# A change to a kernel

A Trainium2 kernel in raw Bass. Each change is traced through the code before it is run; then its result is given, and at the end why.

## The inputs

From the reference program:

~~~python
kernel_name = 'mk_conv_preact_d2_conv_nchw768_r2_ae757d'
~~~

The reference program's inputs, by name, type and shape:

~~~text
x: float32 [8, 384, 32, 32]
L0_conv_w_qkv: float32 [1152, 384]
L0_conv_w_proj: float32 [384, 384]
L0_conv_b_proj: float32 [384]
L1_conv_proj_w: float32 [384, 384, 3, 3]
L1_conv_proj_b: float32 [384]
L1_conv_off_w: float32 [18, 384, 3, 3]
L1_conv_off_b: float32 [18]
L1_conv_mask_w: float32 [9, 384, 3, 3]
L1_conv_mask_b: float32 [9]
L1_conv_gamma: float32 [384]
L1_conv_beta: float32 [384]
~~~

## The kernel

This version passes the check below. Parts that the changes do not touch are left out, as marked.

~~~python
import concourse.bass as bass
from concourse import mybir
from contextlib import ExitStack
import numpy as np
BATCH, CH, HW, PIX = 8, 384, 32, 1024
PART = 128
CT = CH // PART
HEADS, HD = 8, 48
PAIRS = HEADS // 2
HEAD_B = 64
PAIR_ROWS = HEAD_B + HD
QK_COLS = PAIR_ROWS + 1
# ... lines 13 to 20 left out
GRID_ROWS = list(range(POS_CH, LO_ROW)) + list(range(LO_ROW + POS_CH, LO_ROW + POS_CH + POS_CH + 1 - (LO_ROW - POS_CH)))
CONV_TILES = PART // LO_ROW
HALF = 512
QT = PIX // PART
TILE_ROWS = HW // QT
# ... lines 26 to 30 left out
P_BUFS, LAG = 4, 3
PAD = HW + 2
STEPS = HEADS * QT
UNITS = 2 * TAPS
# ... lines 35 to 49 left out
def row_windows(u, reach):
    half, _, ky = unit(u)
# ... lines 52 to 55 left out
def made(u, reach):
    out = []
    for g in range(BOX_X):
        x0, x1 = column_window(u, g, reach)
        rows = row_windows(u, reach)
        if reach == NEAR_OFF:
            first, second, third = rows
            groups = [[first, third], [second]]
# ... lines 64 to 69 left out
        for group in groups:
            segs, o = [], 0
            for r, lo, hi in group:
                segs.append((r, lo, hi, o))
                o += (hi - lo) * (x1 - x0)
            out.append((g, x0, x1, segs, o))
# ... lines 76 to 83 left out
    return divmod(u * per_unit(reach) + c + ring(reach), per_unit(reach))
GROUPS_AT, SHIFT_AT = 18, 20
STATS_AT = {4 + 2 * n: n for n in range(2 * CT)}
NORM_AT = {24: 0, 32: 1, 40: 2}
TRANSPOSE_AT = {38: ("oT", 0, 0), 39: ("oT", 0, 1), 54: ("oT", 1, 0), 55: ("oT", 1, 1), 61: ("oT", 2, 0)}
BIAS_AT = {12: (0,), 13: (1,), 14: (2,)}
Y_AT, Y_STATS_AT = TAPS + 1, TAPS + 2
READERS = {"v": "AD", "qk": "AD", "max": "D", "maxT": "A", "gn": "D", "oT": "AD", "proj": "D", "comb": "AD",
           "pos": "A", "mask": "D", "reach": "D", "hx": "A", "hy": "D"}
QK = [("qk", i, w, h) for i in range(PAIRS) for w in range(2) for h in range(2)]
MAXIMA = [("max", i, n) for i in range(PAIRS) for n in range(4 * QT)]
DRAIN = QK[0:LAG + 1]
GN_FILL = QK[LAG + 1:LAG + 3]
V_BANKS = (2, 0, 1, 3, 4, 5, 3, 4)
V_PRODUCTS = 3 * CT
def slot_fills():
    samples, convs, maxima, made = [[] for _ in range(UNITS)], [[] for _ in range(UNITS)], list(MAXIMA), list(QK[LAG + 3:])
    convs[0] = made[:2]
    made = made[2:]
    due = []
    for u in range(1, UNITS):
        samples[u], maxima = maxima[:4], maxima[4:]
        convs[u], due = due, []
        convs[u] += made[:2]
        made = made[2:]
        count = 2 if u < 5 else 4
        convs[u] += maxima[:count]
        maxima = maxima[count:]
        due = [("maxT", n[1]) for n in samples[u] + convs[u] if n[0] == "max" and n[2] == 4 * QT - 1]
    if maxima or made or due != [("maxT", PAIRS - 1)]:
        raise ValueError("all chunks must have a slot")
    return samples, convs
SAMPLE_FILL, CONV_FILL = slot_fills()
LAST_MAX = [u for i in range(2) for u in range(UNITS) if MAXIMA[(i + 1) * 4 * QT - 1] in SAMPLE_FILL[u] + CONV_FILL[u]]
ALONE_AT = {1: 1, LAST_MAX[0]: 2, LAST_MAX[1]: 3}
def beside(u, start):
    fills = CONV_FILL[u] if start else []
    if u + 2 >= UNITS:
        return fills
# ... lines 123 to 147 stand in the diff
    out += [("comb",), ("pos", 0), ("reach",), ("mask", 0), ("pos", 1), ("mask", 1)]
    return with_readers(out)
def tap_chunks(reach, start):
    out = [(("hx", 0, g), "A", 1) for g in range(BOX_X)]
    out += [(("hy", 0, c), "D", weight(reach)) for c in range(ring(reach))]
    for u in range(UNITS):
        for c in range(per_unit(reach)):
            if start and c < len(SAMPLE_FILL[u]):
                out += with_readers([SAMPLE_FILL[u][c]])
            nu, nc = ahead(u, c, reach)
            if nu < UNITS:
                if nc < BOX_X:
                    out.append((("hx", nu, nc), "A", 1))
                out.append((("hy", nu, nc), "D", weight(reach)))
        out += with_readers(beside(u, start))
    if start:
# ... lines 164 to 172 stand in the diff
class Section:
    def __init__(self, chunks, before, batch=0, banks=2):
        self.banks = banks
        self.chunks, self.follows, self.start = chunks, bool(before), len(before)
        self.index = {n: g for g, (n, _, _) in enumerate(chunks)}
        self.base = {w: batch * reads(PER_BATCH, w) + reads(before, w) for w in "FAD"}
    def at(self, name, who):
        return self.base[who] + reads(self.chunks[:self.index[name] + 1], who)
    def bank(self, name):
        return (self.start + self.index[name]) % self.banks
    def replaced(self, name):
        g = self.index[name] - self.banks
        if g >= 0:
            return [(w, self.base[w] + reads(self.chunks[:g + 1], w)) for w in self.chunks[g][1]]
# ... lines 187 to 202 stand in the diff
PER_P = UNITS * CT
PER_HATS, PER_SPLIT_HATS = UNITS, UNITS - 1
BOTH = HEAD_B + LO_ROW + TAPS
def build(nc, x, wqk, wv, wp, wd, wc, bias_p, bias_c, bias_d, gamma, beta, c16, grid, c32, out, x1_d, y_d):
    fp32, fp16, bf16 = mybir.dt.float32, mybir.dt.float16, mybir.dt.bfloat16
    ALU, ACT, AX = mybir.AluOpType, mybir.ActivationFunctionType, mybir.AxisListType
    ctx = ExitStack()
    with ctx:
        def sb(name, shape, dt):
            return ctx.enter_context(nc.sbuf_tensor(name, shape, dt))
        def sem(name):
            return ctx.enter_context(nc.semaphore(name))
        X1 = sb("X1", [128, CT, PIX], fp32)
        XA = sb("XA", [128, CT, 2, PIX], fp16)
        XB = sb("XB", [128, 2, CT, PIX], fp16)
        XP = sb("XP", [128, 2, CT, PAD, PAD], fp16)
        QK4 = sb("QK4", [128, 4, PAIRS, PIX], fp16)
        QH, QL, KH, KL = [QK4[:, n, :, :] for n in range(4)]
        QZ = sb("QZ", [128, 2, 2, PIX], fp16)
        VS = sb("VS", [128, QT, HEADS, VCOL + 1], fp16)
        P32 = sb("P32", [128, P_BUFS, PIX], fp32)
        PL = sb("PL", [128, P_BUFS, PIX], fp16)
        TAPW = CT * CH
        WALL = sb("WALL", [128, (2 * TAPS + 2) * TAPW], fp16)
        WQK = sb("WQK", [128, 2, CT, 2 * PAIRS, QK_COLS], fp16)
        WP = sb("WP", [128, 2, CT, CH], fp16)
        WC = sb("WC", [128, CT * TAPS, 2 * OFF_CH], fp16)
        SEL = sb("SEL", [128, 2 * TAPS + BOX_Y + BOX_X + 1, 128], fp16)
        C32 = sb("C32", [128, 128 + 128 + HEAD_B + 4], fp32)
        BIAS = sb("BIAS", [128, 4, CT], fp32)
        CBIAS = sb("CBIAS", [128, 2], fp32)
        MXP = sb("MXP", [128, 2, 2 * QT, 2], fp32)
        MX = sb("MX", [128, 2 * QT], fp32)
        MR = sb("MR", [2 * QT, 128], fp16)
        ORS = sb("ORS", [128, QT], fp32)
        ST6 = sb("ST6", [128, 6, 6], fp32)
        MV = sb("MV", [128, 2], fp32)
        GM = sb("GM", [128, 8], fp32)
        BST = sb("BST", [128, CT, 2 * BATCH, 6], fp32)
# ... lines 242 to 258 left out
        ON = XP[:, :, :, :, :].rearrange("p a t h w -> p (a t h w)")[:, 0:2 * CT * PIX].bitcast(fp32) \
            .rearrange("p (q c) -> p q c", q=QT)
# ... lines 261 to 275 left out
        O = [R6[:, 4 + n, 0:QT * (HD + 1)].rearrange("p (q d) -> p q d", q=QT) for n in range(2)]
# ... lines 277 to 306 left out
        p_low_dve = sem("p_low_dve")
        p_low_pool = sem("p_low_pool")
# ... lines 309 to 349 left out
        for t in range(CT):
            n = 2 * PAIRS * 2 * HD
            dst = [[WQK[:, hl, t, :, half * HEAD_B:half * HEAD_B + HD] for hl in range(2)] for half in range(2)]
            pieces.append((wqk[:, t * n:(t + 1) * n], n, dst))
        pieces.append((wv, TAPW, [[WALL[:, WVO + hl * TAPW:WVO + (hl + 1) * TAPW] for hl in range(2)]]))
        pieces.append((wp, TAPW, [[WP[:, hl, :, :].rearrange("p t n -> p (t n)") for hl in range(2)]]))
        pieces.append((wc, CT * TAPS * OFF_CH, [[WC[:, :, hl * OFF_CH:(hl + 1) * OFF_CH] for hl in range(2)]]))
        START_PIECES = CT + 1
        for n in range(TAPS):
            pieces.append((wd[:, n * TAPW:(n + 1) * TAPW], TAPW,
# ... lines 360 to 374 left out
        FINAL = [BATCH - 1] + list(range(BATCH - 1))
# ... lines 376 to 383 left out
        START_NAMES = [n for n, _, _ in START]
# ... lines 385 to 398 left out
            return {NEAR_OFF: near, MAX_OFF: far}
        def by_reach(eng, far, taps):
            with eng.If(far < 1):
                taps(NEAR_OFF)
            with eng.Else():
                taps(MAX_OFF)
        block = ctx.enter_context(nc.Block())
        @block.sync
        def _(sp):
            def load_x(b):
                sp.dma_start(X1F, x[bass.ds(b, 1), :, :].rearrange("a p n -> (a p) n")).then_inc(x_in, 16)
            def load_next(b):
                sp.dma_start(XR.rearrange("p t n -> p (t n)"),
                             x[bass.ds(b, 1), :, :].rearrange("a p n -> (a p) n")).then_inc(xa_in, 16)
            def maxima_row(i):
                for hd in range(2):
                    sp.dma_start(QH[hd * HEAD_B + MAX_ROW:hd * HEAD_B + MAX_ROW + 1, i, :],
                                 MR[hd * QT:(hd + 1) * QT, :]).then_inc(maxrow_in, 16)
            def load_piece(n):
                if n >= 3:
                    sp.wait_ge(w_low, n - 2)
                sp.dma_start(stage[n % 3][:, 0:pieces[n][1]], pieces[n][0]).then_inc(stage_in[n % 3], 16)
            for n in range(3):
                load_piece(n)
            load_next(0)
            sp.dma_start(C32[:, :], c32).then_inc(consts_in, 16)
            load_piece(3)
            sp.dma_start(SELF, c16).then_inc(consts_in, 16)
            for n, a in enumerate((bias_p, bias_d, gamma, beta)):
                sp.dma_start(BIAS[:, n, :], a).then_inc(consts_in, 16)
            sp.wait_ge(cleared, 1)
            for r in (0, HEAD_B):
                sp.dma_start(CBIAS[r:r + POS_CH, 0:1], bias_c[0:POS_CH, :]).then_inc(consts_in, 16)
                sp.dma_start(CBIAS[r + LO_ROW:r + LO_ROW + TAPS, 0:1], bias_c[POS_CH:OFF_CH, :]).then_inc(consts_in, 16)
            n = LO_ROW - POS_CH
            sp.dma_start(POSS[POS_CH:LO_ROW, :], grid[0:n, :]).then_inc(consts_in, 16)
            sp.dma_start(POSS[GRID_ROWS[n]:GRID_ROWS[-1] + 1, :], grid[n:POS_CH + 1, :]).then_inc(consts_in, 16)
            load_x(0)
            for n in range(START_PIECES, NP):
# ... lines 438 to 445 stand in the diff
                        sp.wait_ge(act_read, sec.at(QK[-1], "A"))
                        load_next(b)
            def batch(b, more):
                x1_done(b, False)
                sp.dma_start(x1_d[bass.ds(b, 1), :, :].rearrange("a p n -> (a p) n"), X1F).then_inc(x1_out, 16)
                sp.wait_ge(xn_ready, b * 3 + 3)
                sp.wait_ge(xph_ready, b * 3 + 3)
# ... lines 453 to 459 stand in the diff
            batch(BATCH - 2, False)
            x1_done(BATCH - 1, True)
            for k in range(1, min(XS, BATCH)):
                sp.dma_start(XF(k), x1_d[FINAL[k], :, :]).then_inc(xf_in[k % XS], 16)
            sp.wait_ge(y_stats, BATCH)
            if BATCH > 1:
                sp.wait_ge(y_out, BATCH * 16)
            for k in range(1, BATCH):
                if k >= 4:
                    sp.wait_ge(out_done[k % 4], 16 * (k // 4))
                sp.dma_start(YF(k), y_d[FINAL[k], :, :]).then_inc(yf_in[k % 4], 16)
                if k >= XS:
                    sp.wait_ge(added, k - XS + 1)
                    sp.dma_start(XF(k), x1_d[FINAL[k], :, :]).then_inc(xf_in[k % XS], 16)
        @block.gpsimd
        def _(pool):
            XPV = XP[:, :, :, :, :].rearrange("p a t h w -> p (a t) h w")
            def group_rstd(count):
                pool.wait_ge(gn_var, count)
                pool.tensor_tensor(GM[:, 4:5], GM[:, 3:4], MHALF, ALU.pow).then_inc(gn_rstd, 1)
            wqk_cols = WQK[:, :, :, :, :].rearrange("p a t m n -> p (a t m) n")
            pool.memset(wqk_cols[:, :, HD:HEAD_B], 0.0)
            pool.memset(wqk_cols[:, :, PAIR_ROWS:QK_COLS], 0.0)
            pool.memset(POSS[:, :], 0.0)
            pool.memset(QZ[:, :, :, :], 0.0)
            pool.memset(CBIAS[:, :], 0.0)
            pool.memset(RMX[:, :], 0.0)
            pool.memset(VS[:, :, :, 2 * HD:2 * HD + 1], 1.0).then_inc(cleared, 1)
            pool.memset(FMX[:, :], 0.0).then_inc(y_out, 16)
# ... lines 489 to 495 stand in the diff
                    if not final and s == GROUPS_AT + 1:
                        group_rstd(b * 2 + 2)
                pool.wait_ge(chunk_full, before_taps(b, final).at(("oT", CT - 1, 1), "F"))
                zeros = SEL[:, ZERO, 0:PAD].unsqueeze(1).to_broadcast([128, 2 * CT, PAD])
                pool.tensor_tensor(XPV[:, :, 0, :], zeros, zeros, ALU.add)
                pool.memset(XPV[:, :, PAD - 1, :], 0.0)
                for e in (0, PAD - 1):
                    last = pool.memset(XPV[:, :, 1:HW + 1, e], 0.0)
                last.then_inc(border_zero, 1)
                group_rstd(b * 2 + (2 if final else 3))
                def hat_halves(u, split_0, read_count):
                    v, low = TV[:, cols_of(u % 2)], H16
                    pool.wait_ge(dve_read, read_count)
                    pool.tensor_tensor(low, v, IS_LO.to_broadcast([128, HALF]), ALU.mult).then_inc(hats_scaled, 1)
                    pool.wait_ge(hats_scaled, split_0 + u)
                    pool.tensor_tensor(HL[:, u % 2, :], v, low, ALU.subtract).then_inc(hl_ready, 1)
                pool.wait_ge(reach_known, b + 1)
                pool.tensor_tensor(FMX[:, 1:2], FMX[:, 0:1], FMX[:, 0:1], ALU.add)
                far = pool.value_load(FAR[0:1, 0:1])
                secs = tap_sections(pool, b, final)
                m_0 = pool.snap(b * PER_M)
                split_0 = pool.snap(b * PER_SPLIT_HATS)
                mask_1 = pool.snap(before_taps(b, final).at(("mask", 1), "D"))
                def taps(reach):
                    sec = secs[reach]
                    def split_m(u, c):
                        o, cols = slot(u, c, reach), made(u, reach)[c][4]
                        pool.wait_ge(m_high, m_0 + (u * per_unit(reach) + c + 1) * weight(reach))
                        pool.tensor_tensor(MHL[:, 1, o:o + cols], M32[:, o:o + cols], MHL[:, 0, o:o + cols],
                                           ALU.subtract).then_inc(m_low, weight(reach))
                    hat_halves(1, split_0, mask_1)
                    for c in range(ring(reach)):
                        split_m(0, c)
                    for u in range(UNITS):
                        for c in range(per_unit(reach)):
                            nu, nc = ahead(u, c, reach)
                            if nu < UNITS:
                                split_m(nu, nc)
# ... lines 534 to 550 left out
        def _(act):
# ... lines 552 to 568 left out
            def read_chunk(name, sec, b):
# ... lines 570 to 573 left out
                if name[0] == "qk":
                    _, i, w, h = name
# ... lines 576 to 585 left out
                if name[0] == "maxT":
                    ps = chunk(sec, name)
                    if not (isinstance(b, int) and b == 0 and name[1] == 0):
                        act.wait_ge(maxrow_in, b * 32 * PAIRS + 32 * name[1])
                    act.activation(MR[:, :], ps[0:2 * QT, 0:128], ACT.Copy,
                                   scale=-1.0 / MAX_UNIT).then_inc(act_read, 1)
            def heads_alone(sec, i, b):
                if ("max", i - 2, 4 * QT - 1) in sec.index:
                    act.wait_ge(chunk_full, sec.at(("max", i - 2, 4 * QT - 1), "F"))
                if ("qk", i, 0, 1) in sec.index:
                    act.wait_ge(act_read, sec.at(("qk", i, 0, 1), "A"))
                for hd in range(2):
                    rows = slice(hd * HEAD_B, hd * HEAD_B + HD)
                    act.activation(QZ[rows, i % 2, hd, :], QH[rows, i, :], ACT.Copy).then_inc(q_alone, 1)
            act.wait_ge(cleared, 1)
            for n in range(START_PIECES):
                split_piece(n)
            act.wait_ge(consts_in, 16 * 12)
            act.wait_ge(half_bias, 1)
            act.wait_ge(gn_shift, 1)
            for t in range(CT):
                next_halves(t, 0)
            act.wait_ge(x_in, 16)
            for t in range(CT):
                bias_residual(t)
            sec, n = start_section(), START_PIECES
            for name in START_NAMES:
                read_chunk(name, sec, 0)
                if name[0] == "qk" and name[1] < 2 and name[2:] == (1, 1):
                    heads_alone(sec, name[1], 0)
                if name[0] == "maxT" and name[1] + 2 < PAIRS:
                    heads_alone(sec, name[1] + 2, 0)
                if name[0] in ("v", "qk") and n < NP:
                    split_piece(n)
                    n += 1
            def y_out_of_psum(b, half):
                act.wait_ge(y_full, b * 2 + half + 1)
                for t in (0, 2):
                    act.activation(YS[:, t, cols_of(half)], R6[:, CT + t, :], ACT.Identity,
                                   bias=BIAS[:, 1, t:t + 1], scale=W_UN).then_inc(y_act, 1)
            def after_taps(b):
                read_chunk(("maxT", PAIRS - 1), tap_section(b, NEAR_OFF), b + 1)
                act.wait_ge(y_act, b * 4 + 4)
                act.wait_ge(y_dve, b * 2 + 2)
                act.dma_start(y_d[bass.ds(b, 1), :, :].rearrange("a p n -> (a p) n"), YSF).then_inc(y_out, 16)
            def batch(b, first, final):
                sec = before_taps(b, final)
                if not first:
                    y_out_of_psum(b - 1, 1)
                for s in range(STEPS):
                    act.wait_ge(scores_full, b * STEPS + s + 1)
                    if s >= P_BUFS:
                        act.wait_ge(pv_done, b * STEPS + s - P_BUFS + 1)
# ... lines 639 to 646 stand in the diff
                        next_halves(NORM_AT[s], b + 1)
                if not final:
                    for name in DRAIN:
                        read_chunk(name, sec, b + 1)
                read_chunk(("oT", CT - 1, 1), sec, b)
                if not final:
                    heads_alone(sec, 0, b + 1)
                if not final:
                    read_chunk(GN_FILL[0], sec, b + 1)
                act.wait_ge(gn_shift, b * 2 + (2 if final else 3))
                for t in range(CT):
                    act.activation(in_boxes(XN[:, t, :]),
                                   X1[:, t, :].rearrange("p (y g x) -> p g y x", g=BOX_X, x=BOX_C), ACT.Identity,
                                   bias=GM[:, 5:6], scale=GM[:, 4:5]).then_inc(xn_ready, 1)
                    if t == 0 and not final:
                        read_chunk(GN_FILL[1], sec, b + 1)
                for t in range(CT):
                    act.wait_ge(xt_full, b * CT + t + 1)
                    for k in range(2):
                        act.activation(XT[:, 0, 4 * k:4 * k + 4, t * 128:(t + 1) * 128],
                                       R6[:, t % 2 * 2 + k, :].rearrange("p (j c) -> p j c", j=4),
                                       ACT.Copy).then_inc(xt_high, 1)
                for h in range(2):
                    act.wait_ge(conv_full, b * 2 + h + 1)
                    act.activation(CV[:, cols_of(h)], R6[:, 4 + h, :], ACT.Copy).then_inc(conv_read, 1)
                act.wait_ge(dve_read, sec.at(("comb",), "D"))
                act.activation(MSK, chunk(sec, ("comb",))[0:BOTH, :], ACT.Tanh, bias=CBIAS[0:BOTH, 1:2],
                               scale=0.5).then_inc(act_read, 1)
                act.wait_ge(act_read, sec.at(("comb",), "A"))
                def mask_high(h):
                    r = h * HEAD_B + LO_ROW
                    act.activation(POSS[MASK_ROW:MASK_ROW + TAPS, cols_of(h)], MSK[r:r + TAPS, :],
                                   ACT.Copy).then_inc(mask_high_done, 1)
                def v_halves(n):
                    act.wait_ge(v_full, b * QT + n + 1)
                    act.activation(VS[:, n, :, HD:2 * HD],
                                   R6[:, V_BANKS[n], 0:CH].rearrange("p (h d) -> p h d", d=HD),
                                   ACT.Copy, scale=W_UN).then_inc(v_high, 1)
                mask_high(0)
# ... lines 686 to 704 left out
                def taps(reach):
# ... lines 706 to 726 left out
                    for u in range(UNITS):
# ... lines 728 to 752 left out
                        if not final and u in ALONE_AT:
                            heads_alone(sec, ALONE_AT[u], b + 1)
# ... lines 755 to 773 left out
        def _(dve):
# ... lines 775 to 781 left out
            def expect(name, count):
                if chained[1] != count:
# ... lines 784 to 807 left out
            def group_shift(count):
                dve.wait_ge(gn_rstd, count)
# ... lines 810 to 814 left out
            def read_chunk(name, sec, b):
# ... lines 816 to 823 left out
                if name[0] == "qk":
                    _, i, w, h = name
# ... lines 826 to 830 left out
                if name[0] == "oT":
                    _, t, h = name
# ... lines 833 to 836 left out
                if name[0] == "max":
                    n = name[2]
                    dve.reduce_max(MXP[:, name[1] % 2, n // 2, n % 2:n % 2 + 1], chunk(sec, name)[:, :], AX.X).then_inc(dve_read, 1)
                    if n == 4 * QT - 1:
                        dve.wait_ge(dve_read, sec.at(name, "D"))
                        dve.reduce_max(MX[:, :], MXP[:, name[1] % 2, :, :], AX.X).then_inc(max_ready, 1)
            dve.wait_ge(cleared, 1)
            for n in range(START_PIECES):
                split_piece(n)
            dve.wait_ge(consts_in, 16 * 12)
            dve.tensor_scalar_mul(CBIAS[:, 1:2], CBIAS[:, 0:1], 0.5).then_inc(half_bias, 1)
            chain_from(0)
            dve.wait_ge(xa_in, 16)
            for n in range(6):
                last = half_stats(n, XR)
            partition_stats(last)
            sec, n = start_section(), START_PIECES
            read_chunk(("gn", 0), sec, 0)
            group_shift(1)
            for t in range(CT):
                next_lower(t, 0)
            for name in START_NAMES[1:]:
                read_chunk(name, sec, 0)
                if name[0] in ("v", "qk") and n < NP:
                    split_piece(n)
                    n += 1
            expect("START_LINKS", START_LINKS)
            def y_out_of_psum(b, half):
                dve.wait_ge(y_full, b * 2 + half + 1)
                dve.tensor_scalar(YS[:, 1, cols_of(half)], R6[:, CT + 1, :], W_UN, BIAS[:, 1, 1:2],
                                  ALU.mult, ALU.add).then_inc(y_dve, 1)
            def y_half_stats(b, half):
                dve.wait_ge(y_act, b * 4 + 2 * half + 2)
                dve.wait_ge(y_dve, b * 2 + half + 1)
                for t in range(CT):
                    last = dve.bn_stats(BST[:, t, bass.ds(b * 2 + half, 1), :].rearrange("p a s -> p (a s)"),
                                        YS[:, t, cols_of(half)])
                return last
            def after_taps(b):
                y_out_of_psum(b, 1)
                y_half_stats(b, 1).then_inc(y_stats, 1)
            def batch(b, first, final):
                if not first:
                    after_taps(b - 1)
                chain_from(b * BATCH_LINKS + START_LINKS)
# ... lines 882 to 888 stand in the diff
                    if not final:
                        if s in STATS_AT:
                            if STATS_AT[s] == 0:
                                dve.wait_ge(xa_in, b * 16 + 32)
                            last = half_stats(STATS_AT[s], XR)
                            if STATS_AT[s] == 5:
                                partition_stats(last)
                        if s == SHIFT_AT:
# ... lines 897 to 903 stand in the diff
                    if s >= LAG and (s - LAG) % QT == QT - 1:
                        block = (s - LAG) // QT
                        i, h = divmod(block, 2)
                        dve.wait_ge(pv_done, b * STEPS + s - LAG + 1)
                        if block == 0:
                            dve.wait_ge(y_out, b * 16 + 16)
                        link(dve.reciprocal(ORS[:, :], O[block % 2][:, :, HD]))
                        for hd in range(2):
                            head, rows = 2 * i + hd, slice(hd * 4, hd * 4 + 4)
                            last = dve.tensor_tensor(ON[:, 4 * h:4 * h + 4, head * HD:(head + 1) * HD],
                                                     O[block % 2][:, rows, 0:HD],
                                                     ORS[:, rows].unsqueeze(2).to_broadcast([128, 4, HD]), ALU.mult)
                        last.then_inc(o_norm, 1)
                if not final:
                    for name in DRAIN[LAG:]:
                        read_chunk(name, sec, b + 1)
                read_chunk(("oT", CT - 1, 1), sec, b)
                dve.wait_ge(x_biased, b * 3 + 3)
                for n in range(6):
                    t, h = divmod(n, 2)
                    dve.scalar_tensor_tensor(X1[:, t, cols_of(h)], chunk(sec, ("proj", t, h))[:, :], W_UN,
                                             X1[:, t, cols_of(h)], ALU.mult, ALU.add).then_inc(dve_read, 1)
                    dve.wait_ge(dve_read, sec.at(("proj", t, h), "D"))
                    last = half_stats(n, X1)
                partition_stats(last)
                if not final:
                    read_chunk(GN_FILL[0], sec, b + 1)
                group_var(("gn", 1), sec)
                group_shift(b * 2 + (2 if final else 3))
                dve.wait_ge(border_zero, b + 1)
                dve.wait_ge(gn_shift, b * 2 + (2 if final else 3))
                for t in range(CT):
                    dve.tensor_scalar(XP[:, 0, t, 1:HW + 1, 1:HW + 1], X1[:, t, :].rearrange("p (y x) -> p y x", x=HW),
                                      GM[:, 4:5], GM[:, 5:6], ALU.mult, ALU.add).then_inc(xph_ready, 1)
                if not final:
                    read_chunk(GN_FILL[1], sec, b + 1)
                def transposed_lower(t):
                    for k in range(2):
                        dve.wait_ge(xt_high, b * 2 * CT + 2 * t + k + 1)
# ... lines 943 to 972 left out
                def v_lower(n):
                    dve.wait_ge(v_high, b * QT + n + 1)
# ... lines 975 to 1005 left out
                def taps(reach):
                    sec = secs[reach]
                    def products_of_hats(u, c):
                        g, x0, x1, segs, _ = made(u, reach)[c]
# ... lines 1010 to 1014 left out
                        for _, lo, hi, at in segs:
# ... lines 1016 to 1075 left out
        def _(pe):
            def bank(sec, name):
                for w, count in sec.replaced(name):
                    pe.wait_ge(count_of[w], count)
# ... lines 1080 to 1084 left out
            def group_mean(name, sec, count):
                pe.wait_ge(gn_stats, count)
                pe.matmul(bank(sec, name)[:, 0:2], GMAT, MV[:, :], start=True, stop=True).then_inc(chunk_full, 1)
            def fill_chunk(name, sec, b):
# ... lines 1089 to 1099 left out
                if name[0] == "qk":
                    _, i, w, h = name
# ... lines 1102 to 1104 left out
                if name[0] == "max":
                    _, i, n = name
                    hd, q, h = n // (2 * QT), n // 2 % QT, n % 2
                    if n == 0:
                        made = sec.at(("qk", i, 1, 1), "A") if ("qk", i, 1, 1) in sec.index else sec.base["A"]
                        pe.wait_ge(act_read, made)
                        pe.wait_ge(q_alone, b * 2 * PAIRS + 2 * i + 2)
                    pe.matmul(bank(sec, name)[:, :], QZ[0:PAIR_ROWS, i % 2, hd, q * 128:(q + 1) * 128],
                              KH[0:PAIR_ROWS, i, cols_of(h)], start=True, stop=True).then_inc(chunk_full, 1)
                if name[0] == "oT":
                    _, t, h = name
                    last_head = ((t + 1) * 128 - 1) // HD
                    pe.wait_ge(o_norm, b * 2 * PAIRS + last_head // 2 * 2 + h + 1)
                    out = bank(sec, name)
                    for q in range(4):
                        last = pe.transpose(out[:, q * 128:(q + 1) * 128], ON[:, 4 * h + q, t * 128:(t + 1) * 128],
                                            IDENT)
                    last.then_inc(chunk_full, 1)
                if name[0] == "maxT":
                    pe.wait_ge(max_ready, b * PAIRS + name[1] + 1)
                    pe.transpose(bank(sec, name)[0:2 * QT, 0:128], MX[:, :], IDENT).then_inc(chunk_full, 1)
            pe.wait_ge(cleared, 1)
            pe.wait_ge(w_low, START_PIECES)
            pe.wait_ge(consts_in, 16 * 12)
            sec = start_section()
            for name in START_NAMES:
                fill_chunk(name, sec, 0)
            for who in "AD":
                pe.wait_ge(count_of[who], reads(START, who))
            for n in (4, 5):
                pe.matmul(R6[:, n, :], SEL[:, ZERO, :], SELF[:, 0:HALF], start=True, stop=True)
            pe.wait_ge(w_low, NP)
            def batch(b, first, final):
                sec = before_taps(b, final)
                def scores(s):
                    i, s16 = divmod(s, 2 * QT)
                    h, kt = divmod(s16, QT)
                    if s16 == 0:
                        pe.wait_ge(maxrow_in, b * 32 * PAIRS + 32 * (i + 1))
                    if s == 1 and not first:
                        pe.wait_ge(y_act, b * 4)
                        pe.wait_ge(y_dve, b * 2)
                    if s >= 2:
                        pe.wait_ge(p_exp, b * STEPS + s - 1)
                    for n, (k, q, rows) in enumerate(((KH, QH, HD + 1), (KL, QH, HD), (KH, QL, HD))):
                        for hd in range(2):
                            r = hd * HEAD_B
                            last = pe.matmul(ST[s % 2][:, cols_of(hd)],
                                             k[r:r + rows, i, kt * 128:(kt + 1) * 128],
                                             q[r:r + rows, i, cols_of(h)], start=(n == 0), stop=(n == 2))
# ... lines 1155 to 1164 stand in the diff
                        hd, q = divmod(n, 4)
                        head = block // 2 * 2 + hd
                        out, pixels = O[block % 2][:, n, :], slice(n * 128, (n + 1) * 128)
                        pe.matmul(out, high_view(s)[:, pixels], VS[:, kt, head, HD:VCOL],
                                  start=(kt == 0 and n == 0), stop=False, skip_group_check=True)
                        pe.matmul(out[:, 0:HD], high_view(s)[:, pixels], VS[:, kt, head, 0:HD],
                                  start=False, stop=False, skip_group_check=True)
                        last = pe.matmul(out, PL[:, s % P_BUFS, pixels], VS[:, kt, head, HD:VCOL],
                                         start=False, stop=(kt == QT - 1), skip_group_check=True)
                    last.then_inc(pv_done, 1)
# ... lines 1175 to 1181 stand in the diff
                                fill_chunk(name, sec, b)
                    elif not final:
                        fill_chunk(DRAIN[s - STEPS], sec, b + 1)
                    if s >= LAG:
                        pv(s - LAG)
                if not final:
                    fill_chunk(DRAIN[LAG], sec, b + 1)
                fill_chunk(("oT", CT - 1, 1), sec, b)
                pe.wait_ge(dve_read, sec.at(("oT", CT - 1, 1), "D"))
                for t in range(CT):
                    for h in range(2):
                        products(bank(sec, ("proj", t, h))[:, :],
                                 [(WP[:, wp_, k, t * 128:(t + 1) * 128], XB[:, xp_, k, cols_of(h)])
                                  for k in range(CT) for wp_, xp_ in ((0, 0), (0, 1), (1, 0))]).then_inc(chunk_full, 1)
                if not final:
                    fill_chunk(GN_FILL[0], sec, b + 1)
                group_mean(("gn", 1), sec, b * 2 + (2 if final else 3))
                if not final:
                    fill_chunk(GN_FILL[1], sec, b + 1)
                outs = [R6[:, 4 + h, :] for h in range(2)]
                shifts = [(t, kx, ky) for t in range(CT) for kx in range(KX) for ky in range(KY)]
                def transposed(t):
                    pe.wait_ge(xn_ready, b * 3 + t + 1)
                    if t == 2:
                        pe.wait_ge(xt_low, b * 2 * CT + 2)
                    for j in range(BOXES):
                        last = pe.transpose(R6[:, t % 2 * 2 + j // 4, j % 4 * 128:(j % 4 + 1) * 128],
                                            XN[:, t, j * 128:(j + 1) * 128], IDENT)
                    last.then_inc(xt_full, 1)
                for a, ready, w_parts in ((0, xph_ready, 2), (1, xpl_ready, 1)):
                    for h in range(2):
                        m = a * 2 * len(shifts)
                        for t, kx, ky in shifts:
                            if h == 0 and (kx, ky) == (0, 0):
                                if a == 0 and t < 2:
                                    transposed(t)
                                pe.wait_ge(ready, b * 3 + t + 1)
                            for part in range(w_parts):
                                row, r = h * (HW // 2) + ky, m % CONV_TILES * LO_ROW
# ... lines 1221 to 1229 left out
                v_free = {0: (xt_low, b * 2 * CT + 4), 1: (xt_low, b * 2 * CT + 2 * CT), 4: (conv_read, b * 2 + 1),
                          5: (conv_read, b * 2 + 2), 6: (v_low, b * QT + 4), 7: (v_low, b * QT + 5)}
                def next_v(n, first=0, end=V_PRODUCTS):
                    if first == 0 and n in v_free:
                        pe.wait_ge(*v_free[n])
                    for m in range(first, end):
# ... lines 1236 to 1276 left out
                def taps(reach):
# ... lines 1278 to 1289 left out
                    def y_hats(u, c):
                        g, x0, x1, segs, _ = made(u, reach)[c]
# ... lines 1292 to 1297 left out
                    def sample(u, c, x_part, m_part):
                        g, x0, x1, segs, _ = made(u, reach)[c]
# ... lines 1300 to 1308 left out
                    def convolve(u, first, end):
                        tap = u % TAPS * TAPW
                        for n in range(first, end):
                            part, (t, ct) = n // (CT * CT), divmod(n % (CT * CT), CT)
                            if n == 0:
                                if u == 0 and not final:
                                    pe.wait_ge(v_low, b * QT + QT)
# ... lines 1316 to 1339 left out
                    if not final:
                        pe.wait_ge(v_low, b * QT + 3)
# ... lines 1342 to 1384 left out
                fill_chunk(("maxT", PAIRS - 1), sec, b + 1)
# ... lines 1386 to 1424 left out
def kernel(x, L0_conv_w_qkv, L0_conv_w_proj, L0_conv_b_proj, L1_conv_proj_w, L1_conv_proj_b, L1_conv_off_w,
# ... lines 1426 to 1429 left out
    qkv = np.asarray(L0_conv_w_qkv).reshape(3, PAIRS, 2, HD, PART, CT)
# ... lines 1431 to 1463 left out
~~~

## The check

Each version is built for the chip and then run in the instruction-level simulator with its race detector on. The run must end, and the outputs must be finite and agree with the reference within bounds. A version can fail by a data race, a semaphore race, a deadlock, NaN or inf, wrong values, a read of memory that it has not written, or a refusal by the build. The simulator fills memory that was never written with NaN and refuses most reads of bytes that still belong to an earlier tile.

## Change 1, to the kernel above

~~~diff
--- before.py
+++ after.py
@@ -123,25 +123,30 @@
     return [("pos", u + 2)] + fills[:1] + [("mask", u + 2)] + fills[1:]
 def spots(n):
     return ([2, 6] + [13 + 13 * k // max(1, n - 2) for k in range(n - 2)])[:n]
-def step_chunks(s, start):
-    out = [TRANSPOSE_AT[s]] if s in TRANSPOSE_AT else []
+def first_fills():
+    maxima, fills, due = MAXIMA[4 * QT:], [[] for _ in range(STEPS)], []
+    for s in range(STEPS):
+        fills[s], due = due, []
+        count = 9 * (s + 1) // 4 - 9 * s // 4
+        due = [("maxT", n[1]) for n in maxima[:count] if n[2] == 4 * QT - 1]
+        fills[s], maxima = fills[s] + maxima[:count], maxima[count:]
+    return fills
+FIRST_FILL = first_fills()
+def step_chunks(s, start, first=False):
+    out = list(FIRST_FILL[s]) if first else []
+    out += [TRANSPOSE_AT[s]] if s in TRANSPOSE_AT else []
     return out + ([("gn", 0)] if start and s == GROUPS_AT else [])
 def with_readers(names):
     return [(n, READERS[n[0]], 1) for n in names]
 def start_chunks():
     out = [("gn", 0)] + [("v", n) for n in range(QT)] + QK[0:4]
-    maxima = list(MAXIMA)
+    maxima = MAXIMA[:4 * QT]
     for n in range(4, len(QK)):
         out += [QK[n]] + maxima[:3]
         maxima = maxima[3:]
-    for name in maxima:
-        out.append(name)
-    for i in range(PAIRS):
-        last = out.index(MAXIMA[4 * QT * (i + 1) - 1])
-        out.insert(min(last + 5, len(out)), ("maxT", i))
-    return with_readers(out)
-def batch_chunks(start):
-    out = sum((step_chunks(s, start) for s in range(STEPS)), [])
+    return with_readers(out + [("maxT", 0)])
+def batch_chunks(start, first=False):
+    out = sum((step_chunks(s, start, first) for s in range(STEPS)), [])
     out += (DRAIN if start else []) + [("oT", CT - 1, 1)]
     out += [("proj", t, h) for t in range(CT) for h in range(2)]
     out += (GN_FILL[:1] if start else []) + [("gn", 1)] + (GN_FILL[1:] if start else [])
@@ -164,9 +169,11 @@
         out += with_readers([("maxT", PAIRS - 1)])
     return out
 START = start_chunks()
-BEFORE_TAPS, LAST_BEFORE = batch_chunks(True), batch_chunks(False)
+FIRST_BEFORE, BEFORE_TAPS, LAST_BEFORE = batch_chunks(True, True), batch_chunks(True), batch_chunks(False)
 if (len(BEFORE_TAPS) + len(tap_chunks(NEAR_OFF, True))) % 2:
     BEFORE_TAPS = [(("pass", ""), "", 1)] + BEFORE_TAPS
+    FIRST_BEFORE = [(("pass", ""), "", 1)] + FIRST_BEFORE
+FIRST_MORE = sum((with_readers(fills) for fills in FIRST_FILL), [])
 PER_BATCH = BEFORE_TAPS + tap_chunks(NEAR_OFF, True)
 def reads(chunks, who):
     return sum(w for _, r, w in chunks if (r != "" if who == "F" else who in r))
@@ -187,16 +194,28 @@
         return [(w, self.base[w]) for w in "AD"] if self.follows else []
 def start_section():
     return Section(START, [], banks=START_BANKS)
+def is_first(b):
+    return isinstance(b, int) and b == 0
 def before_taps(b, final=False):
-    return Section(LAST_BEFORE if final else BEFORE_TAPS, START, b)
+    if is_first(b):
+        return Section(FIRST_BEFORE, START)
+    return Section(LAST_BEFORE if final else BEFORE_TAPS, START + FIRST_MORE, b)
 def tap_section(b, reach, final=False):
-    return Section(tap_chunks(reach, not final), START + (LAST_BEFORE if final else BEFORE_TAPS), b)
+    return Section(tap_chunks(reach, not final), START + FIRST_MORE + (LAST_BEFORE if final else BEFORE_TAPS), b)
 for _final in (False, True):
     for _who in "FAD":
         if reads(tap_chunks(NEAR_OFF, not _final), _who) != reads(tap_chunks(MAX_OFF, not _final), _who):
             raise ValueError("both reaches must count alike")
-DVE_STEPS = [s for s in range(STEPS) if s % 2 == 0]
-POOL_STEPS = [s for s in range(STEPS) if s not in DVE_STEPS]
+POOL_STEPS = [s for s in range(STEPS) if s % 2]
+FIRST_POOL = [s for s in range(STEPS) if (s % 3 if s < 44 else s % 2)]
+def pool_steps(b):
+    return FIRST_POOL if is_first(b) else POOL_STEPS
+def pool_lows(b, s):
+    earlier = 0 if is_first(b) else b * len(POOL_STEPS) + len(FIRST_POOL) - len(POOL_STEPS)
+    return earlier + pool_steps(b).index(s) + 1
+def dve_lows(b, s):
+    earlier = 0 if is_first(b) else b * (STEPS - len(POOL_STEPS)) + len(POOL_STEPS) - len(FIRST_POOL)
+    return earlier + [k for k in range(STEPS) if k not in pool_steps(b)].index(s) + 1
 START_LINKS, BATCH_LINKS = 3, 15
 GN_LINKS = 3
 PER_M = UNITS * UNIT_COUNT
@@ -438,8 +457,8 @@
                 load_piece(n)
             def x1_done(b, final):
                 sp.wait_ge(dve_read, before_taps(b, final).at(("proj", CT - 1, 1), "D"))
-            def rows_and_next(sec, b, more):
-                for i in range(PAIRS):
+            def rows_and_next(sec, b, more, pairs=range(PAIRS)):
+                for i in pairs:
                     sp.wait_ge(act_read, sec.at(("maxT", i), "A"))
                     maxima_row(i)
                     if i == 0 and more:
@@ -453,7 +472,8 @@
                 sp.wait_ge(x1_out, b * 16 + 16)
                 load_x(b + 1)
                 rows_and_next(tap_section(b, NEAR_OFF), b + 2, more)
-            rows_and_next(start_section(), 1, True)
+            rows_and_next(start_section(), 1, True, range(1))
+            rows_and_next(before_taps(0), 1, False, range(1, PAIRS))
             batch(0, True)
             with sp.Fori(1, BATCH - 2) as b:
                 batch(b, True)
@@ -489,7 +509,7 @@
             pool.wait_ge(consts_in, 16 * 12)
             group_rstd(1)
             def batch(b, final):
-                for s in POOL_STEPS:
+                for s in pool_steps(b):
                     pool.wait_ge(p_exp, b * STEPS + s + 1)
                     pool.tensor_tensor(PL[:, s % P_BUFS, :], P32[:, s % P_BUFS, :], high_view(s),
                                        ALU.subtract).then_inc(p_low_pool, 1)
@@ -639,8 +659,10 @@
                     act.activation(P32[:, s % P_BUFS, :], ST[s % 2], ACT.Exp, scale=SCALE).then_inc(p_exp, 1)
                     if s == 0 and not first:
                         after_taps(b - 1)
-                    for name in step_chunks(s, not final):
+                    for name in step_chunks(s, not final, is_first(b)):
                         read_chunk(name, sec, b)
+                        if name[0] == "maxT" and name[1] + 2 < PAIRS:
+                            heads_alone(sec, name[1] + 2, b)
                     if not final and s in NORM_AT:
                         if NORM_AT[s] == 0:
                             act.wait_ge(gn_shift, b * 2 + 2)
@@ -882,7 +904,7 @@
                 sec = before_taps(b, final)
                 for s in range(STEPS + LAG):
                     if s < STEPS:
-                        for name in step_chunks(s, not final):
+                        for name in step_chunks(s, not final, is_first(b)):
                             read_chunk(name, sec, b)
                     elif not final:
                         read_chunk(DRAIN[s - STEPS], sec, b + 1)
@@ -897,7 +919,7 @@
                             group_shift(b * 2 + 2)
                         if s - 1 in NORM_AT:
                             next_lower(NORM_AT[s - 1], b + 1)
-                    if s in DVE_STEPS:
+                    if s < STEPS and s not in pool_steps(b):
                         dve.wait_ge(p_exp, b * STEPS + s + 1)
                         dve.tensor_tensor(PL[:, s % P_BUFS, :], P32[:, s % P_BUFS, :], high_view(s),
                                           ALU.subtract).then_inc(p_low_dve, 1)
@@ -1155,10 +1177,10 @@
                     last.then_inc(scores_full, 1)
                 def pv(s):
                     block, kt = divmod(s, QT)
-                    if s in POOL_STEPS:
-                        pe.wait_ge(p_low_pool, b * len(POOL_STEPS) + POOL_STEPS.index(s) + 1)
+                    if s in pool_steps(b):
+                        pe.wait_ge(p_low_pool, pool_lows(b, s))
                     else:
-                        pe.wait_ge(p_low_dve, b * len(DVE_STEPS) + DVE_STEPS.index(s) + 1)
+                        pe.wait_ge(p_low_dve, dve_lows(b, s))
                     if kt == 0 and block > 1:
                         pe.wait_ge(o_norm, b * 2 * PAIRS + block - 1)
                     for n in range(QT):
@@ -1175,7 +1197,7 @@
                 for s in range(STEPS + LAG):
                     if s < STEPS:
                         scores(s)
-                        for name in step_chunks(s, not final):
+                        for name in step_chunks(s, not final, is_first(b)):
                             if name[0] == "gn":
                                 group_mean(name, sec, b * 2 + 2)
                             else:
~~~

### Trace

1. Diff in order.
 - `first_fills`/`FIRST_FILL`: spreads pairs 1 to 3 of the maxima, with their `maxT`, over steps 0 to 43 of batch 0.
 - `step_chunks(..., first)`: puts these fills ahead of `oT` and `gn`.
 - `start_chunks`: keeps only pair 0 maxima and ends with `("maxT", 0)`.
 - `batch_chunks`, `FIRST_BEFORE`, `FIRST_MORE`: new chunk lists, with the `pass` filler on both only if the count is odd.
 - `before_taps`/`tap_section`: new bases for `chunk_full`, `act_read`, `dve_read`, and for the two chunk banks.
 - `FIRST_POOL`, `pool_lows`, `dve_lows`: a new split of the `PL` subtractions in batch 0, and counts of `p_low_pool`, `p_low_dve`.
 - SP `rows_and_next(..., pairs)`: pair 0 from the start section, pairs 1 to 3 from batch 0; touches `maxrow_in`, `QH`, `XR`.
 - Pool, Act, DVE and PE loops take the new lists; Act calls `heads_alone` after a `maxT` in a step (`QZ`, `q_alone`).

2. Fill arithmetic. `9*(s+1)//4 - 9*s//4` gives 2 at s=0, 2 at s=1, 2 at s=2, 3 at s=3. The cumulative count is 31 after s=13 and 33 after s=14, so step 14 holds `max(1,31)` and `max(2,0)`, and `maxT 1` opens step 15. It is 63 after s=27 and 65 after s=28, so step 28 holds `max(2,31)` and `max(3,0)`; `maxT 2` opens step 29. It is 9*43//4 = 96 after s=42, so `maxT 3` opens step 43. All 96 maxima and 3 transposes are placed, 99 chunks.

3. Start section. After `QK[0:4]`, twelve rounds each add one QK and up to three maxima. The 32 maxima of pair 0 run out at `QK[14]`; `maxT 0` follows `QK[15]`. `max(0,0)` waits for `("qk",0,1,1)` on `act_read` and `q_alone` 2, both produced by Act at `QK[3]`, earlier in Act's order. The 24 `v` and `qk` names remain, so the `split_piece` counts hold.

4. Do the section bases agree? For batch 0, `Section(FIRST_BEFORE, START)` starts at the counts of START. Its total is that of `BEFORE_TAPS` plus `FIRST_MORE`. `tap_section(0, ...)` starts at START + FIRST_MORE + BEFORE_TAPS, the same sum. Batch 1 starts at START + FIRST_MORE + one `PER_BATCH`, and the last batch at seven. Bank parity: the 99 extra chunks are odd, but every later `len(before)` includes them, and `PER_BATCH` is made even, so the bank chosen by `(start + index) % 2` alternates without a repeat at the border. A leading `pass` has no reader; index 1 then waits for the base counts of A and D, which covers index 2 as well.

5. Can the first maxima of batch 0 read unfinished operands? `("qk",1,1,1)` is not in this index, so `made` is `sec.base["A"]`, every Act read of START, which includes `KH`. PE additionally executes `pe.wait_ge(count_of[who], reads(START, who))`. `QZ` slot 1 for pair 1 was filled after `QK[7]`; `max(1,0)` asks q_alone >= 4.

6. `QZ` reuse. Pair 2 goes in slot 0, written by `heads_alone(sec, 2, 0)` after `maxT 0` in START, behind a wait on `max(0,31)`. `max(2,0)` at step 14 asks q_alone 6, already issued. Pair 3 goes in slot 1, written after `maxT 1` at step 15, and waits `chunk_full` for `max(1,31)`, which is in the batch 0 index. `max(3,0)` at step 28 asks q_alone 8. The next batch's pair 0 is written after the last `oT`, whose `chunk_full` lies beyond `max(2,31)`. Slots close.

7. `MXP`, `MX`, `MR`. DVE reduces pair 1 into `MX` at step 14, behind its own wait on `dve_read`. The START transpose of pair 0 precedes every `chunk_full` of batch 0 that DVE awaited. Pair 2 overwrites `MX` at step 28, after DVE has awaited chunks filled later than `maxT 1`. TensorE matmuls complete in program order by the Trainium skill (TensorE: Matmul & The Clock Gate), so a later chunk's count covers the transpose. `MR`: Act waits maxrow_in >= 32, 64, 96 for pairs 1, 2, 3; SP issues a pair only after `act_read` reaches that `maxT`. No two pairs are in flight on `maxrow_in` together.

8. Do scores get their row in time, or is there a cycle? `scores(16)` waits for 64. PE fills `maxT 1` in step 15, before `scores(16)`; Act reads it after exp 15; SP issues two DMAs. Likewise `maxT 2` at 29 before `scores(32)`, and `maxT 3` at 43 before `scores(48)`. SP is idle in `rows_and_next(before_taps(0), ...)` until then, and its next duty, `x1_done(0)`, comes much later. `load_next(1)` is issued after `maxT 0` and `QK[-1]`, before pair 1's wait, so DVE's `xa_in` wait of 32 at step 4 is met.

9. Bank waits inside a step. PE issues `scores(s)`, the fills of s, then `pv(s - 3)`. DVE reads the fills of s before its `PL` work of s; its `pv_done` wait at s=10 is for step 7, issued by PE after the fills of 10. Act's exp of s needs pv of s-4, in PE's step s-1. No edge points forward. `oT` at 38 needs o_norm 3 (DVE at s=26) and at 39 needs 4 (s=34).

10. Counts of the split. DVE takes 0, 3, ..., 42 (15 steps) and 44, 46, ..., 62 (10): 25. Pool takes 29 + 10 = 39. For b=1, `pool_lows` starts at 32 + 39 - 32 = 39, `dve_lows` at 32 + 32 - 39 = 25. Exact. `PL` slot reuse still goes through `p_exp`, which Act raises only after `pv_done` of s-4. The new `s < STEPS` guard keeps DVE out of steps 64 to 66.

11. Pool's `group_rstd` sits under `s == GROUPS_AT + 1`, step 19. 19 % 3 = 1, so 19 is in `FIRST_POOL`. The shift at DVE step 20 and the normalisation from 24 are then fed.

12. Does every engine enter batch 0 with a Python integer? SP prints `batch(0, True)` ahead of `sp.Fori(1, BATCH - 2)`. Act, DVE and PE have a `first` argument. Pool's `batch(b, final)` has none, and its driver is left out. If its loop began at a register 0, `is_first` would be false and the step lists would disagree. No printed line shows that.

13. Links: `max` reads use `dve_read`, not `link` in the printed lines; `maxT` is Act only. `BATCH_LINKS` is undisturbed. No new buffer or operand kind appears; `max` and `maxT` use the same instructions as before.

14. Forecast: no printed line yields a fault. The riskiest new access is the `QZ` slot 1 rewrite for pair 3 during batch 0, closed by the `chunk_full` wait on `("max", i - 2, 4 * QT - 1)`. The residual doubt is Pool's unseen loop start.

Verdict before the run: it passes the check (chance of passing: 82 in 100).

### Result

The version passed the check. It also gave the right result on a Trainium2 chip.

## Why change 1 passed

A near version deadlocked:

~~~text
DeadlockException: Deadlock detected!
simulate(): machine quiescent with 42 timeline(s) still parked — deadlock:
  core 0 I-109: parked on SemWait { wait: SyncWait { sync_type: semaphore, id: 112, ant_name: Some("dve_read"), wait_mode: sem_ge_imm, wait_value: Some(170), wait_reg: None }, receive_overhead_ns: 0 }
  core 0 I-20070: parked on SemWait { wait: SyncWait { sync_type: semaphore, id: 112, ant_name: Some("dve_read"), wait_mode: sem_ge_imm, wait_value: Some(161), wait_reg: None }, receive_overhead_ns: 29 }
[cut]
~~~

From that version to this one:

~~~diff
--- before.py
+++ after.py
@@ -920,5 +920,5 @@
                         if s - 1 in NORM_AT:
                             next_lower(NORM_AT[s - 1], b + 1)
-                    if s not in pool_steps(b):
+                    if s < STEPS and s not in pool_steps(b):
                         dve.wait_ge(p_exp, b * STEPS + s + 1)
                         dve.tensor_tensor(PL[:, s % P_BUFS, :], P32[:, s % P_BUFS, :], high_view(s),
~~~

The most breakable place is DVE's loop `for s in range(STEPS + LAG)`, which runs to s=66, while Pool's list covers only 0 to 63. The old test `s in DVE_STEPS` was bounded by its list. A plain complement is not: 64, 65 and 66 are also outside `pool_steps(b)`.

The near version lacked `s < STEPS and`. In batch 0 at s=64, DVE reads `DRAIN[0]`, then would execute `dve.wait_ge(p_exp, b * STEPS + s + 1)`, a wait for 65. Act's 64 exponentials of batch 0 give 64; the 65th belongs to batch 1.

The counts fit. START gives 57 D reads (1 + 8 + 16 + 32). Batch 0's steps add 96 maxima, 5 `oT` and 1 `gn`: 159. `DRAIN[0]` makes 160, and DVE stops. The parked wait for 161 is likely PE's bank wait before filling `DRAIN[3]`, which replaces `DRAIN[1]`. The wait for 170 is likely SP's `x1_done`: three more drains, the last `oT` and six `proj` reach 170. Without those chunks Act cannot leave batch 0, so the cycle closes.

The rule comes from the code: a semaphore wait must be met by increments reachable without the waiter passing that wait. The guard removes the three extra trips.

The trace in hindsight. The forecast was right. Step 10 decided it: "The new `s < STEPS` guard keeps DVE out of steps 64 to 66." It did not follow what those trips would await, namely `p_exp` 65 in batch 0, and step 14 ranked the `QZ` rewrite as riskiest instead. The recounted fills (31, 33, 63, 65, 96), the 25 and 39 steps, and the `o_norm` needs of 3 and 4 all agree with the code. Step 12 rested on left-out lines for Pool's driver; the pass is consistent with Pool entering batch 0 with a Python integer, so that doubt is settled for this version.

To carry over. When a membership test on a list is replaced by the complement of another list, check it over the whole range of the loop, drain trips included, and compute what each extra trip would wait for.
